# A change to a kernel

A Trainium2 kernel in raw Bass. Each change is traced through the code before it is run; then its result is given, and at the end why.

## The inputs

From the reference program:

~~~python
kernel_name = 'mk_adj_ffn_d1_adj_r2_3ca6a2'
_drawn_inputs = setup_inputs
def setup_inputs(seed: int=0):
    np.random.seed(seed)
    _w = jnp.asarray
    def _rec_inputs():
        import jax
        import jax.numpy as jnp
        _gk = jax.random.key(seed)
        x = -0.0002928 + 1 * jax.random.normal(jax.random.fold_in(_gk, 1), (128, 128, 128), jnp.float32)
        _a = jax.random.bernoulli(jax.random.fold_in(_gk, 2), 0.125, (128, 128))
        adj = _a.astype(jnp.int32)
        return (x, adj)
    x, adj = _rec_inputs()
    def _L0_gnn_setup():
        import jax, jax.numpy as jnp
        import numpy as np
        LEAKY_ALPHA = 0.2
        key = jax.random.key(seed)
        k1, k2, k3, k4 = jax.random.split(key, 4)
        B, N, Fin, Fout = (8, 1024, 128, 128)
        h = jax.random.normal(k1, (B, N, Fin), dtype=jnp.float32)
        adj = jax.random.randint(k2, (N, N), 0, 2, dtype=jnp.int32)
        W = jax.random.normal(k3, (Fin, Fout), dtype=jnp.float32) * (1.414 * (6.0 / (Fin + Fout)) ** 0.5)
        a = jax.random.normal(k4, (2 * Fout, 1), dtype=jnp.float32) * (1.414 * (6.0 / (2 * Fout + 1)) ** 0.5)
        return {'h': h, 'adj': adj, 'W': W, 'a': a}
    _L0_gnn_all = _L0_gnn_setup()
    _L0_gnn_in = {k: v for k, v in _L0_gnn_all.items() if k in ('W', 'a')}
    del _L0_gnn_all
    def _L0_ffn_setup():
        import jax, jax.numpy as jnp
        import numpy as np
        TOP_K = 2
        LN_EPS = 1e-05
        key = jax.random.key(seed)
        ks = jax.random.split(key, 8)
        B, S, D, E, H = (16, 512, 128, 8, 512)
        x = jax.random.normal(ks[0], (B, S, D), dtype=jnp.float32)
        Wr = jax.random.normal(ks[1], (D, E), dtype=jnp.float32) * 0.1
        br = jnp.zeros((E,), dtype=jnp.float32)
        ln_g = jnp.ones((E, D), dtype=jnp.float32)
        ln_b = jnp.zeros((E, D), dtype=jnp.float32)
        W1 = jax.random.normal(ks[2], (E, D, H), dtype=jnp.float32) * (1.0 / np.sqrt(D))
        b1 = jnp.zeros((E, H), dtype=jnp.float32)
        W2 = jax.random.normal(ks[3], (E, H, D), dtype=jnp.float32) * (1.0 / np.sqrt(H))
        b2 = jnp.zeros((E, D), dtype=jnp.float32)
        return {'x': x, 'Wr': Wr, 'br': br, 'ln_g': ln_g, 'ln_b': ln_b, 'W1': W1, 'b1': b1, 'W2': W2, 'b2': b2}
    _L0_ffn_all = _L0_ffn_setup()
    _L0_ffn_in = {k: v for k, v in _L0_ffn_all.items() if k in ('Wr', 'br', 'ln_g', 'ln_b', 'W1', 'b1', 'W2', 'b2')}
    del _L0_ffn_all
    return {'x': x, 'adj': adj, 'L0_gnn_W': _L0_gnn_in['W'], 'L0_gnn_a': _L0_gnn_in['a'], 'L0_ffn_Wr': _L0_ffn_in['Wr'], 'L0_ffn_br': _L0_ffn_in['br'], 'L0_ffn_ln_g': _L0_ffn_in['ln_g'], 'L0_ffn_ln_b': _L0_ffn_in['ln_b'], 'L0_ffn_W1': _L0_ffn_in['W1'], 'L0_ffn_b1': _L0_ffn_in['b1'], 'L0_ffn_W2': _L0_ffn_in['W2'], 'L0_ffn_b2': _L0_ffn_in['b2']}
def setup_inputs(seed=0):
    import zlib
    import numpy as np
    out = dict(_drawn_inputs(seed))
    spreads = {'L0_ffn_br': (0.0, 0.1),
     'L0_ffn_ln_g': (1.0, 0.2),
     'L0_ffn_ln_b': (0.0, 0.286),
     'L0_ffn_b1': (0.0, 0.288),
     'L0_ffn_b2': (0.0, 0.1)}
    factors = {}
    for name, (base, spread) in spreads.items():
        noise = np.random.default_rng([zlib.crc32(name.encode()), seed]).standard_normal(out[name].shape)
        drawn = base * np.exp(spread * noise) if base else spread * noise
        out[name] = jnp.asarray(drawn.astype(out[name].dtype))
    for name, factor in factors.items():
        out[name] = (out[name] * factor).astype(out[name].dtype)
    return out
~~~

## The kernel

This version passes the check below. Parts that the changes do not touch are left out, as marked.

~~~python
import concourse.bass as bass
from concourse import mybir
from contextlib import ExitStack
F32 = mybir.dt.float32
F16 = mybir.dt.float16
BF16 = mybir.dt.bfloat16
I32 = mybir.dt.int32
ALU = mybir.AluOpType
ACT = mybir.ActivationFunctionType
AXX = mybir.AxisListType.X
B, N, D = 128, 128, 128
E, H = 8, 512
HC = H // 128
GB = 4
NG = B // GB
CB = 8
BLK = 4 * GB
PAIRS = 2 * B * N
TP = 256
# ... lines 20 to 28 stand in the diff
def program(nc, x, adj, W, a, Wr, br, ln_g, ln_b, W1, b1, W2, b2, out):
    ctx = ExitStack()
    with ctx:
        def sb(name, shape, dt=F32):
            return ctx.enter_context(nc.sbuf_tensor(name, shape, dt))
        def sem(name):
            return ctx.enter_context(nc.semaphore(name))
        rows_d = nc.dram_tensor("rows_d", [E * CAP + TP, ROW], I32).ap()
        y_d = nc.dram_tensor("y_d", [PAIRS, D], F32).ap()
        ps = ctx.enter_context(nc.psum_tensor("ps", [128, 8, 512], F32))
        def bank(n):
            return ps[:, n, :].rearrange("p (b d) -> p b d", b=GB)
        ps_hT, ps_wh, ps_s, ps_pT, ps_att, ps_xT = (bank(n) for n in range(6))
        ps_l = ps[:, 6, 0:GB * E].rearrange("p (b e) -> p b e", e=E)
        ps_r = ps[:, 7, 0:BLK * E].rearrange("p (b e) -> p b e", e=E)
        ident = sb("ident", [128, 128])
        ident16 = sb("ident16", [128, 128], F16)
# ... lines 46 to 59 stand in the diff
        ident_b = sb("ident_b", [128, 128], BF16)
        w_gnn = sb("w_gnn", [128, 128])
        w_gnnT = sb("w_gnnT", [128, 128])
# ... lines 63 to 83 left out
        xhl = sb("xhl", [128, 4, GB, 2 * D], F16)
        st1 = sb("st1", [128, 2, GB, 6])
        mv1 = sb("mv1", [128, 2, GB, 2])
        nbias1 = sb("nbias1", [128, 2, GB])
        h = sb("h", [128, 2, GB, D])
        hT = sb("hT", [128, 2, GB, 128])
        wh = sb("wh", [128, 2, GB, D])
        e_sc = sb("e_sc", [128, 2, GB, 128])
# ... lines 92 to 95 left out
        pT = sb("pT", [128, 2, GB, 128])
        hp = sb("hp", [128, 2, GB, D])
        ex = sb("ex", [128, 2, GB, D])
# ... lines 99 to 104 stand in the diff
        nbias2 = sb("nbias2", [128, 2, GB])
        unsc = sb("unsc", [128, 2, GB])
        xn = sb("xn", [128, 2, GB, D])
        xnT = sb("xnT", [128, 2, GB, 128])
        lg = sb("lg", [128, BLK, E])
# ... lines 110 to 113 left out
        pick = sb("pick", [128, 2, BLK])
# ... lines 115 to 118 left out
        seen = sb("seen", [128, E])
        seen_b = sb("seen_b", [128, E], BF16)
        gap = sb("gap", [128, BLK])
        egap = sb("egap", [128, BLK])
# ... lines 123 to 142 stand in the diff
        s_cols = sem("s_cols")
        s_wT_T = sem("s_wT_T")
        s_wT = sem("s_wT")
# ... lines 146 to 148 left out
        s_prep = sem("s_prep")
# ... lines 150 to 155 left out
        s_b2_moved = sem("s_b2_moved")
        s_x_in = sem("s_x_in")
        s_veps_set = sem("s_veps_set")
# ... lines 159 to 165 stand in the diff
        s_hT = sem("s_hT")
        s_wh_ps = sem("s_wh_ps")
        s_wh = sem("s_wh")
        s_s_ps = sem("s_s_ps")
        s_relu = sem("s_relu")
        s_leaky = sem("s_leaky")
        s_nmx = sem("s_nmx")
        s_p = sem("s_p")
        s_pT_ps = sem("s_pT_ps")
        s_pT = sem("s_pT")
        s_att_ps = sem("s_att_ps")
        s_rsm = sem("s_rsm")
        s_rtot = sem("s_rtot")
        s_hp = sem("s_hp")
# ... lines 180 to 185 left out
        s_vq = sem("s_vq")
# ... lines 187 to 192 left out
        s_l_ps = sem("s_l_ps")
        s_l = sem("s_l")
        s_route = sem("s_route")
        s_gap = sem("s_gap")
        s_egap = sem("s_egap")
# ... lines 198 to 205 stand in the diff
        s_pads = sem("s_pads")
        s_rT_ps = sem("s_rT_ps")
        s_rT = sem("s_rT")
# ... lines 209 to 213 left out
        s_yw = sem("s_yw")
# ... lines 215 to 217 left out
        s_scat = [sem(f"s_scat{n}") for n in range(2)]
        s_rows_in = [sem(f"s_rows_in{n}") for n in range(RB)]
        s_y_out = [sem(f"s_y_out{n}") for n in range(YB)]
        s_y_in = [sem(f"s_y_in{n}") for n in range(2)]
        def since(n, first):
            return not isinstance(n, int) or n >= first
        class Chain:
            def __init__(self, eng, sem, base, steps):
                self.eng, self.sem, self.base, self.steps, self.n = eng, sem, base, steps, 0
            def __call__(self, ins):
                self.n += 1
                ins.then_inc(self.sem, 1)
                self.eng.wait_ge(self.sem, self.base + self.n)
            def end(self):
                assert self.n == self.steps, self.n
        def group(g):
            return not isinstance(g, int) or 0 <= g < NG
        def of(g, b=None):
# ... lines 236 to 249 stand in the diff
            return k == 1 and not (isinstance(s, int) and s < 5)
        TURNS_B = (NT - 2 - 2) // RB
        def phase_b(eng, slot):
# ... lines 253 to 259 left out
        def tile(t):
            return not isinstance(t, int) or 0 <= t < NT
# ... lines 262 to 279 left out
        def _(sp):
# ... lines 281 to 310 left out
            sp.wait_ge(s_b2_parts, 2)
            sp.dma_start(b2_hl[0:1, :], b2_h[:, :]).then_inc(s_b2_moved, 16)
            sp.dma_start(b2_hl[1:2, :], b2_l[:, :]).then_inc(s_b2_moved, 16)
            with sp.Fori(4, B // CB) as i:
                load_x(i)
            sp.wait_ge(s_tab, 1)
            for q in range(2):
                sp.wait_ge(s_scat[q], 128 * (NG // 2))
# ... lines 319 to 325 left out
            sp.wait_ge(s_pads, 16 * (E + 1))
            def load_rows(t, k):
                r = sp.value_load(tabs[0:1, bass.ds(t, 1)], min_val=0, max_val=E * CAP)
                sp.dma_start(row_in[:, k, :, :], rows_d[bass.ds(r, TP), :].rearrange("(c p) r -> p c r", p=128))\
                    .then_inc(s_rows_in[k], 16)
            for k in range(RB):
# ... lines 332 to 339 stand in the diff
                sp.wait_ge(s_y_out[q], 32 * NT // YB)
            yv = y_d.rearrange("(b n k) d -> n b (k d)", n=N, k=2)
            ov = out.rearrange("b n d -> n b d")
            def load_y(c, q):
                sp.dma_start(y_in(q), yv[:, bass.ds(c * CB, CB), :]).then_inc(s_y_in[q], 16)
            def store(c):
                sp.wait_ge(s_c_sum, c + 1)
                v = bass.ds(c * CB, CB)
                sp.dma_start(ov[:, v, :], x1[:, v, :]).then_inc(s_stored, 16)
# ... lines 349 to 354 left out
            for q in range(2):
                store(B // CB - 2 + q)
            sp.wait_ge(s_stored, 16 * (B // CB))
# ... lines 358 to 394 stand in the diff
                    pool.wait_ge(s_yw, s + 1)
                    pool.nop(nofuse=True)
# ... lines 397 to 410 stand in the diff
                    act.activation(w1h[:, e * H:(e + 1) * H], w_stage[:, 0, :], ACT.Copy,
# ... lines 412 to 421 stand in the diff
                    for b in range(GB):
# ... lines 423 to 429 stand in the diff
                        act.wait_ge(s_hT_ps, g - 1)
# ... lines 431 to 437 stand in the diff
                    act.activation(egap[:, :], gap[:, :], ACT.Exp).then_inc(s_egap, 1)
                g, q = s + 1, (k + 1) % 2
                if group(g):
                    act.wait_ge(s_pT_ps, g + 1)
                    if since(g, 2):
                        act.wait_ge(s_att_ps, g - 1)
                    act.copy(pT[:, q, :, :], ps_pT).then_inc(s_pT, 1)
                g, q = s - 1, (k - 1) % 2
                if group(g):
# ... lines 447 to 450 left out
                    act.nop(nofuse=True)
                    for b in range(GB):
# ... lines 453 to 489 stand in the diff
                t, q = s + 2, k % 2
                if tile(t):
                    act.wait_ge(s_rT_ps, t + 1)
                    if since(t, 2):
                        act.wait_ge(s_up_ps, t - 1)
                    act.copy(rT[:, q, :], ps_rT(q)).then_inc(s_rT, 1)
                t, q = s + 1, (k + 1) % 2
                if tile(t):
# ... lines 498 to 501 left out
                    for c in range(HC):
                        last = act.activation(hid(q)[:, c, :], ps_up(q)[:, c, :], ACT.Gelu,
                                              bias=b1c[:, bass.ds(e * HC + c, 1)], scale=1.0 / WS)
                    last.then_inc(s_gelu, 1)
# ... lines 506 to 528 stand in the diff
            prep(dve.tensor_tensor(mask_bias[:, :], mask_bias[:, :], ident[:, :], ALU.max))
            prep(dve.tensor_scalar(mask_bias[:, :], mask_bias[:, :], 1.0, -NEG, ALU.subtract, ALU.mult))
# ... lines 531 to 533 left out
            dve.memset(veps[:, :, :], 1.0).then_inc(s_veps_set, 1)
            dve.tensor_scalar(b2_h[:, :], b2_f[:, :], WS, None, ALU.mult).then_inc(s_b2_parts, 1)
            dve.wait_ge(s_b2_parts, 1)
            dve.scalar_tensor_tensor(b2_l[:, :], b2_f[:, :], WS, b2_h[:, :], ALU.mult, ALU.subtract).then_inc(s_b2_parts, 1)
            dve.wait_ge(s_cols_T, 1)
            dve.tensor_copy(cols[:, 0:50], ps[:, 0, 0:50]).then_inc(s_cols, 1)
            dve.wait_ge(s_cols, 1)
            dve.tensor_scalar(g_ws[:, :], cols[:, 32:40], WS, None, ALU.mult).then_inc(s_cols, 1)
            dve.wait_ge(s_wT_T, 1)
            dve.tensor_copy(w_gnnT[:, :], ps[:, 1, 0:128]).then_inc(s_wT, 1)
            dve.wait_ge(s_wa_mm, 1)
            dve.tensor_copy(br_rep[:, :], ps[:, 2, 2:2 + E])
            dve.tensor_copy(wa[:, :], ps[:, 2, 0:2]).then_inc(s_wa, 1)
# ... lines 547 to 549 left out
            def stats(g, q, st, s_stats):
                dve.nop(nofuse=True)
                for b in range(GB):
                    last = dve.bn_stats(st[:, q, b, :], x1_of(g, b))
                last.then_inc(s_stats, 1)
            def mean_variance(g, q, st, mv, s_stats, s_aggr):
                dve.wait_ge(s_stats, g + 1)
                dve.nop(nofuse=True)
                for b in range(GB):
                    last = dve.bn_aggr(mv[:, q, b, :], st[:, q, b, :])
                last.then_inc(s_aggr, 1)
            ALLE = [128, BLK, E]
            def picks(j, c):
                dve.wait_ge(s_l, j * 4 + 4)
                c(dve.tensor_tensor(lg[:, :, :], lg[:, :, :], spread(br_rep[:, :], ALLE, 1), ALU.add))
                for src, top, oh, n in ((lg, top1, oh1, 0), (lg2, top2, oh2, 1)):
# ... lines 566 to 571 left out
                    if n == 0:
                        c(dve.scalar_tensor_tensor(lg2[:, :, :], oh1[:, :, :], -3e38, lg[:, :, :], ALU.mult, ALU.add))
                        dve.tensor_copy(seen_b[:, :], seen[:, :]).then_inc(s_seen, 1)
                dve.tensor_tensor(both[:, :, :], oh1[:, :, :], oh2[:, :, :], ALU.add).then_inc(s_both, 1)
                dve.tensor_tensor(gap[:, :], top2[:, :], top1[:, :], ALU.subtract).then_inc(s_gap, 1)
            def places(j, c, k, ids_of):
                dve.wait_ge(s_both, j + 1)
                c(dve.tensor_reduce(blk_sum[:, :], both[:, :, :].rearrange("p b e -> p e b"), AXX, ALU.add))
                dve.tensor_tensor(seen[:, :], seen[:, :], blk_sum[:, :], ALU.add)
# ... lines 581 to 590 stand in the diff
                c(dve.tensor_tensor(lg2[:, :, :], rk[:, :, :], oh2[:, :, :], ALU.mult))
                dve.tensor_reduce(pos[:, 0, :], eq[:, :, :], AXX, ALU.add)
                c(dve.tensor_reduce(pos[:, 1, :], lg2[:, :, :], AXX, ALU.add))
            def rows(g, q, k):
# ... lines 595 to 607 stand in the diff
                    dve.scalar_tensor_tensor(w1l[:, v], w_stage[:, 0, :], g_ws[:, e:e + 1], w1h[:, v],
                                             ALU.mult, ALU.subtract).then_inc(s_w_lo, 1)
                    dve.wait_ge(s_w_hi, 2 * e + 2)
                    dve.scalar_tensor_tensor(w2l[:, v], w_stage[:, 1, :], WS, w2h[:, v],
                                             ALU.mult, ALU.subtract).then_inc(s_w_lo, 1)
                    if e == E - 1:
                        dve.wait_ge(s_b1_mm, E)
                        dve.tensor_tensor(b1c[:, :], ps[:, 7, 0:E * HC], cols[:, 0:E * HC], ALU.add).then_inc(s_b1c, 1)
                q, q1 = k % 2, (k + 1) % 2
                if group(s):
                    dve.wait_ge(s_p, s + 1)
                    dve.reciprocal(rsm[:, q, :], sm[:, q, :]).then_inc(s_rsm, 1)
                if group(s + 1):
                    dve.wait_ge(s_relu, s + 2)
# ... lines 622 to 656 stand in the diff
                if group(s):
# ... lines 658 to 666 stand in the diff
                                             ALU.max, ALU.add).then_inc(s_x1, 1)
                    dve.wait_ge(s_x1, s + 1)
# ... lines 669 to 674 left out
                if group(s):
                    mean_variance(s, q, st2, mv2, s_stats2, s_aggr2)
# ... lines 677 to 683 stand in the diff
                    c = Chain(dve, s_vq_chain, s * 3, 3)
                    c(dve.tensor_scalar(veps[:, q, GB:2 * GB], mv2[:, q, :, 1], EPS, None, ALU.add))
# ... lines 686 to 688 left out
                    dve.tensor_scalar(veps[:, q, 2 * GB:], veps[:, q, 2 * GB:], EPS, None, ALU.add).then_inc(s_vq, 1)
                if group(s - 1):
                    dve.wait_ge(s_xn_hi, s)
# ... lines 692 to 703 stand in the diff
            c(dve.tensor_scalar(jump[:, :], til[:, :], -float(TP), float(CAP), ALU.mult, ALU.add))
            c(dve.memset(ef[:, :], 0.0))
            c(dve.tensor_scalar(rf[:, :], tile_no[:, :], float(TP), None, ALU.mult))
            for e in range(1, E):
                c(dve.tensor_scalar(past[:, :], tile_no[:, :], t0[:, e:e + 1], None, ALU.is_ge))
                c(dve.tensor_tensor(ef[:, :], ef[:, :], past[:, :], ALU.add))
# ... lines 710 to 722 stand in the diff
                        dve.wait_ge(s_down_ps, t - 1)
                    dve.tensor_copy(hid_h(q), hid(q)).then_inc(s_hid_hi, 1)
                    dve.wait_ge(s_hid_hi, t + 1)
                    dve.tensor_tensor(hid_l(q), hid(q), hid_h(q), ALU.subtract).then_inc(s_hid_lo, 1)
            phase_b(dve, slot_b)
            with dve.Fori(0, B // CB // 2) as i:
                for q in range(2):
                    v = bass.ds(i * 2 * CB + q * CB, CB)
                    dve.wait_ge(s_y_in[q], i * 16 + 16)
                    dve.tensor_tensor(x1[:, v, :], x1[:, v, :], y_in(q)[:, :, 0:D], ALU.add).then_inc(s_c_half, 1)
                    dve.wait_ge(s_c_half, i * 2 + (q + 1))
                    dve.scalar_tensor_tensor(x1[:, v, :], x1[:, v, :], -1.0, y_in(q)[:, :, D:2 * D],
# ... lines 735 to 741 stand in the diff
            pe.wait_ge(s_cols, 1)
            pe.wait_ge(s_wT, 1)
            pe.matmul(ps[:, 2, 0:2], w_gnnT[:, :], cols[:, 48:50], start=True, stop=True)
            pe.matmul(ps[:, 2, 2:2 + E], ones_row[:, :], br_row[:, :], start=True, stop=True).then_inc(s_wa_mm, 1)
            pe.wait_ge(s_reps, 1)
            def transposes(dst, src, q):
                for b in range(GB):
# ... lines 749 to 782 stand in the diff
                    if since(g, 1):
                        pe.wait_ge(s_wh, g)
                    for b in range(GB):
                        last = pe.matmul(ps_wh[:, b, :], hT[:, q, b, :], w_gnn[:, :], start=True, stop=True)
                    last.then_inc(s_wh_ps, 1)
                    if since(g, 1):
                        pe.wait_ge(s_leaky, g)
                    pe.matmul(ps_s, ident_b[:, :], mask_b[:, :].unsqueeze(1).to_broadcast([128, GB, 128]),
                              start=True, stop=False)
                    pe.matmul(ps_s, wa2_rep[:, :], hT[:, q, :, :], start=False, stop=False)
# ... lines 793 to 798 stand in the diff
                    pe.wait_ge(s_b1c, 1)
                    if not (isinstance(j, int) and j == 0):
                        if since(j, 1):
                            pe.wait_ge(s_route, j * ROUTE)
# ... lines 803 to 808 left out
                    last = pe.matmul(ps_r, tri_b[:, :], both[:, :, :], start=False, stop=True)
                    last.then_inc(s_rank_ps, 1)
                g, q = s - 1, (k - 1) % 2
                if group(g):
# ... lines 813 to 817 left out
                    if since(g, 1):
                        pe.wait_ge(s_l, g)
                    for b in range(GB):
                        last = pe.matmul(ps_l[:, b, :], xnT[:, q, b, :], wr[:, :], start=True, stop=True)
                    last.then_inc(s_l_ps, 1)
            phase_a(pe, slot)
            pe.wait_ge(s_tab_chain, 1)
            pe.matmul(ps[:, 7, 0:E], ones_b[:, :], seen_b[:, :], start=True, stop=True).then_inc(s_cnt_ps, 1)
            pe.wait_ge(s_b2_moved, 32)
# ... lines 827 to 835 stand in the diff
                    pe.wait_ge(s_rows_in[kr], (t - kr) * (16 // RB) + 16)
                    if since(t, 2):
                        pe.wait_ge(s_rT, t - 1)
                    for part in range(2):
                        for c in range(2):
                            n = part * 2 + c
                            last = pe.transpose(ps_rT(q)[:, n * 128:(n + 1) * 128],
                                                row_in[:, kr, c, part * (D // 2):(part + 1) * (D // 2)].bitcast(F16), ident16[:, :])
# ... lines 844 to 850 stand in the diff
                    for c in range(HC):
                        v = bass.ds(e * H + c * 128, 128)
                        pe.matmul(ps_up(q)[:, c, :], w1h[:, v], rT[:, q, 0:TP], start=True, stop=False)
                        pe.matmul(ps_up(q)[:, c, :], w1h[:, v], rT[:, q, TP:], start=False, stop=False)
                        last = pe.matmul(ps_up(q)[:, c, :], w1l[:, v], rT[:, q, 0:TP], start=False, stop=True)
# ... lines 856 to 862 stand in the diff
                    pe.matmul(ps_y(q), ones2[:, :], b2_hl[:, bass.ds(e * D, D)].unsqueeze(1).to_broadcast([2, 2, D]),
                              start=True, stop=False)
                    for c in range(HC):
                        v = bass.ds(e * H + c * D, D)
                        for part, w in ((hid_h, w2h), (hid_l, w2h), (hid_h, w2l)):
                            for half in range(2):
                                last = pe.matmul(ps_y(q)[:, half, :], part(q)[:, c, half * 128:(half + 1) * 128], w[:, v],
                                                 start=False, stop=c == HC - 1 and w is w2l and half == 1)
                    last.then_inc(s_down_ps, 1)
# ... lines 872 to 893 left out
~~~

## The check

Each version is built for the chip and then run in the instruction-level simulator with its race detector on. The run must end, and the outputs must be finite and agree with the reference within bounds. A version can fail by a data race, a semaphore race, a deadlock, NaN or inf, wrong values, a read of memory that it has not written, or a refusal by the build. The simulator fills memory that was never written with NaN and refuses most reads of bytes that still belong to an earlier tile.

## Change 1, to the kernel above

~~~diff
--- before.py
+++ after.py
@@ -20,9 +20,10 @@
 NT = PAIRS // TP + E
 RB, YB = 8, 4
 CAP = B * N + TP
-ROW = D + 2
+META = 4
+ROW = D + META
 EPS = 1e-5
-ROUTE = 19
+ROUTE = 20
 SLOPE = 0.2
 NEG = -1e30
 WS = 64.0
@@ -46,14 +47,13 @@
         ones_b = sb("ones_b", [128, 128], BF16)
         tri_b = sb("tri_b", [128, 128], BF16)
         ones2 = sb("ones2", [2, 128], F16)
-        minus_half = sb("minus_half", [128, 3 * GB])
         rev = sb("rev", [128, E])
         ecap = sb("ecap", [128, E])
-        ids = sb("ids", [128, B, 2], I32)
+        ids = sb("ids", [128, B], I32)
         pad = sb("pad", [128, ROW], I32)
-        tile_no = sb("tile_no", [1, NT])
+        tile_no = sb("tile_no", [128, NT])
         iota_i = sb("iota_i", [128, 2 * E + NT], I32)
-        zero8 = sb("zero8", [1, E])
+        zero8 = sb("zero8", [128, E])
         adj_i = sb("adj_i", [128, 128], I32)
         mask_bias = sb("mask_bias", [128, 128])
         mask_b = sb("mask_b", [128, 128], BF16)
@@ -99,6 +99,9 @@
         st2 = sb("st2", [128, 2, GB, 6])
         mv2 = sb("mv2", [128, 2, GB, 2])
         veps = sb("veps", [128, 2, 3 * GB])
+        ln_v = sb("ln_v", [128, 3 * GB])
+        rinv0 = sb("rinv0", [128, 3 * GB])
+        newton = sb("newton", [128, 3 * GB])
         rinv = sb("rinv", [128, 2, 3 * GB])
         rec2 = sb("rec2", [128, 2, GB])
         rtot = sb("rtot", [128, 2, GB])
@@ -123,20 +126,24 @@
         den = sb("den", [128, BLK])
         rk = sb("rk", [128, BLK, E])
         pos = sb("pos", [128, 2, BLK])
-        meta = sb("meta", [128, 2, BLK, 2], I32)
-        row_out = sb("row_out", [128, 2, 2, GB, ROW], I32)
+        meta = sb("meta", [128, BLK, META])
+        row_out = sb("row_out", [128, 2, GB, ROW], I32)
         idx = sb("idx", [128, 2, 2 * GB], I32)
-        til_i = sb("til_i", [1, E], I32)
-        til = sb("til", [1, E])
-        t0 = sb("t0", [1, E + 1])
-        jump = sb("jump", [1, E])
-        past = sb("past", [1, NT])
-        rf = sb("rf", [1, NT])
-        ef = sb("ef", [1, NT])
+        til_i = sb("til_i", [128, E], I32)
+        til = sb("til", [128, E])
+        t0 = sb("t0", [128, E + 1])
+        jump = sb("jump", [128, E])
+        past = sb("past", [128, NT])
+        rf = sb("rf", [128, NT])
+        ef = sb("ef", [128, NT])
+        code = sb("code", [128, NT])
         tabs = sb("tabs", [1, 2 * NT + E], I32)
         row_in = sb("row_in", [128, RB, 2, ROW], I32)
         rT = sb("rT", [128, 2, 2 * TP], F16)
         yw = sb("yw", [128, YB, 2, D])
+        is_first = sb("is_first", [128, 2])
+        w_sel = sb("w_sel", [128, RB, 2])
+        y_idx = sb("y_idx", [128, RB, 2], I32)
         s_const = sem("s_const")
         s_w_rows = sem("s_w_rows")
         s_cols_T = sem("s_cols_T")
@@ -159,7 +166,11 @@
         s_stats1 = sem("s_stats1")
         s_aggr1 = sem("s_aggr1")
         s_veps1 = sem("s_veps1")
+        s_ln = sem("s_ln")
+        s_rinv0 = sem("s_rinv0")
+        s_newton = sem("s_newton")
         s_rinv = sem("s_rinv")
+        s_sel = sem("s_sel")
         s_nbias1 = sem("s_nbias1")
         s_h = sem("s_h")
         s_hT_ps = sem("s_hT_ps")
@@ -198,8 +209,7 @@
         s_both = sem("s_both")
         s_seen = sem("s_seen")
         s_rank_ps = sem("s_rank_ps")
-        s_rows1 = sem("s_rows1")
-        s_rows2 = sem("s_rows2")
+        s_rows = sem("s_rows")
         s_cnt_ps = sem("s_cnt_ps")
         s_tab_chain = sem("s_tab_chain")
         s_tab = sem("s_tab")
@@ -236,14 +246,14 @@
             return bass.ds(g * GB, GB) if b is None else bass.ds(g * GB + b, 1)
         def x1_of(g, b):
             return x1[:, of(g, b), :].rearrange("p a d -> p (a d)")
-        LOOP_A = 9
-        TURNS_A = (NG - 3 - LOOP_A) // 4
+        LOOP_A = 8
+        TURNS_A = (NG - 4 - LOOP_A) // 4
         def phase_a(eng, slot):
-            for s in range(-3, LOOP_A):
+            for s in range(-4, LOOP_A):
                 slot(s, s % 4, (s - 5) // 4)
             with eng.Fori(0, TURNS_A) as i:
                 for k in range(4):
-                    slot(i * 4 + (LOOP_A + k), (LOOP_A + k) % 4, i + (LOOP_A - 5) // 4)
+                    slot(i * 4 + (LOOP_A + k), (LOOP_A + k) % 4, i + (LOOP_A - 4) // 4)
             for s in range(LOOP_A + 4 * TURNS_A, NG + 5):
                 slot(s, s % 4, (s - 5) // 4)
         def routes(s, k):
@@ -332,8 +342,7 @@
                 load_rows(k, k)
             with sp.Fori(1, NT // RB) as i:
                 for k in range(RB):
-                    sp.wait_ge(s_rT_ps, i * RB + (k - RB + 1))
-                    sp.wait_ge(s_yw, i * RB + (k - RB + 1))
+                    sp.wait_ge(s_sel, i * (3 * RB) + 3 * (k - RB + 1))
                     sp.wait_ge(s_y_out[k % YB], i * (32 * RB // YB) + (k // YB - 1) * 32)
                     load_rows(i * RB + k, k)
             for q in range(YB):
@@ -358,37 +367,29 @@
         @block.gpsimd
         def _(pool):
             for t, v in ((ident, 0.0), (tri_b, 1.0), (ones_b, 1.0), (ones2, 1.0), (ones_row, 1.0),
-                         (minus_half, -0.5), (seen, 0.0), (zero8, 0.0)):
+                         (seen, 0.0), (zero8, 0.0)):
                 pool.memset(t[:, :], v).then_inc(s_const, 1)
             pool.memset(pad[:, 0:D], 0).then_inc(s_const, 1)
-            pool.memset(pad[:, D:D + 1], PAIRS).then_inc(s_const, 1)
+            pool.memset(pad[:, D:D + 1].bitcast(F32), PAIRS + 1.0).then_inc(s_const, 1)
             pool.memset(pad[:, D + 1:ROW], 0).then_inc(s_const, 1)
-            pool.iota(ids[:, :, :], pattern=[[2 * N, B], [1, 2]], base=0, channel_multiplier=2).then_inc(s_const, 1)
+            pool.iota(ids[:, :], pattern=[[2 * N, B]], base=1, channel_multiplier=2).then_inc(s_const, 1)
             pool.iota(iota_i[:, 0:E], pattern=[[-1, E]], base=E, channel_multiplier=0).then_inc(s_const, 1)
             pool.iota(iota_i[:, E:2 * E], pattern=[[CAP, E]], base=0, channel_multiplier=0).then_inc(s_const, 1)
             pool.iota(iota_i[:, 2 * E:], pattern=[[1, NT]], base=0, channel_multiplier=0).then_inc(s_const, 1)
-            pool.wait_ge(s_const, 15)
+            pool.wait_ge(s_const, 14)
             pool.affine_select(out=ident[:, :], in_=ident[:, :], compare_op=ALU.not_equal, fill=1.0, base=0,
                                pattern=[[-1, 128]], channel_multiplier=1).then_inc(s_const, 1)
             pool.affine_select(out=tri_b[:, :], in_=tri_b[:, :], compare_op=ALU.is_gt, fill=0.0, base=0,
                                pattern=[[1, 128]], channel_multiplier=-1).then_inc(s_const, 1)
             def slot(s, k, j):
-                if group(s) or group(s + 3):
-                    pool.wait_ge(s_veps_set, 1)
-                    if group(s + 3):
-                        pool.wait_ge(s_veps1, s + 4)
-                    if group(s):
-                        pool.wait_ge(s_vq, s + 1)
-                    pool.tensor_tensor(rinv[:, k % 2, :], veps[:, k % 2, :], minus_half[:, :], ALU.pow).then_inc(s_rinv, 1)
                 g, q = s - 5, (k - 5) % 2
                 if group(g):
-                    pool.wait_ge(s_rows1, g + 1)
-                    pool.wait_ge(s_rows2, g + 1)
+                    pool.wait_ge(s_rows, g + 1)
                     pool.nop(nofuse=True)
                     for n in range(2 * GB):
                         pool.indirect_dma_start(
                             rows_d[:, :], bass.IndirectOffsetOnAxis(ap=idx[:, q, n:n + 1], axis=0),
-                            row_out[:, q, n // GB, n % GB, :], None).then_inc(s_scat[q], 16)
+                            row_out[:, q, n % GB, :], None).then_inc(s_scat[q], 16)
             phase_a(pool, slot)
             def slot_b(s, k):
                 if tile(s) and not (isinstance(s, int) and s < 0):
@@ -397,14 +398,14 @@
                     for c in range(2):
                         pool.indirect_dma_start(
                             y_d[:, :],
-                            bass.IndirectOffsetOnAxis(ap=row_in[:, k, c, D:D + 1], axis=0),
+                            bass.IndirectOffsetOnAxis(ap=y_idx[:, k, c:c + 1], axis=0),
                             yw[:, k % YB, c, :], None, bounds_check=PAIRS - 1,
                             oob_is_err=False).then_inc(s_y_out[k % YB], 16)
             phase_b(pool, slot_b)
         @block.scalar
         def _(act):
             def slot(s, k, j):
-                if isinstance(s, int) and s + 3 < E:
+                if isinstance(s, int) and 0 <= s + 3 < E:
                     e = s + 3
                     act.wait_ge(s_cols, 2)
                     act.wait_ge(s_w_staged, 16 * (2 * e + 1))
@@ -412,10 +413,30 @@
                                    scale=g_ws[:, e:e + 1]).then_inc(s_w_hi, 1)
                     act.wait_ge(s_w_staged, 16 * (2 * e + 2))
                     act.activation(w2h[:, e * H:(e + 1) * H], w_stage[:, 1, :], ACT.Copy, scale=WS).then_inc(s_w_hi, 1)
+                if group(s + 3) or group(s - 1):
+                    if group(s + 3):
+                        act.wait_ge(s_veps1, s + 4)
+                    if group(s - 1):
+                        act.wait_ge(s_vq, s)
+                    act.activation(ln_v[:, :], veps[:, (k + 1) % 2, :], ACT.Ln).then_inc(s_ln, 1)
+                    act.wait_ge(s_ln, s + 4)
+                    act.activation(rinv0[:, :], ln_v[:, :], ACT.Exp, scale=-0.5).then_inc(s_rinv0, 1)
+                g, q = s + 2, k % 2
+                if group(g):
+                    act.wait_ge(s_wh_ps, g + 1)
+                    if since(g, 2):
+                        act.wait_ge(s_att_ps, g - 1)
+                    act.copy(wh[:, q, :, :], ps_wh).then_inc(s_wh, 1)
                 g, q = s, k % 2
                 if group(g):
                     act.wait_ge(s_hp, g + 1)
                     act.activation(ex[:, q, :, :], hp[:, q, :, :], ACT.Exp).then_inc(s_ex, 1)
+                g, q = s + 2, k % 2
+                if group(g):
+                    act.wait_ge(s_s_ps, g + 1)
+                    if since(g, 2):
+                        act.wait_ge(s_leaky, g - 1)
+                    act.activation(e_sc[:, q, :, :], ps_s, ACT.Relu, scale=SLOPE - 1.0).then_inc(s_relu, 1)
                 g, q = s + 1, (k + 1) % 2
                 if group(g):
                     act.wait_ge(s_nmx, g + 1)
@@ -423,7 +444,7 @@
                         last = act.activation(p[:, q, b, :], p[:, q, b, :], ACT.Exp, bias=nmx[:, q, b:b + 1],
                                               accum_out=sm[:, q, b:b + 1])
                     last.then_inc(s_p, 1)
-                g, q = s + 2, k % 2
+                g, q = s + 3, (k + 3) % 2
                 if group(g):
                     act.wait_ge(s_nbias1, g + 1)
                     if since(g, 2):
@@ -431,7 +452,7 @@
                     act.nop(nofuse=True)
                     for b in range(GB):
                         last = act.activation(h[:, q, b, :], x1_of(g, b), ACT.Identity, bias=nbias1[:, q, b:b + 1],
-                                              scale=rinv[:, 1 - q, b:b + 1])
+                                              scale=rinv[:, q, b:b + 1])
                     last.then_inc(s_h, 1)
                 if routes(s, k):
                     act.wait_ge(s_gap, j + 1)
@@ -453,37 +474,18 @@
                         last = act.activation(xn[:, q, b, :], x1_of(g, b), ACT.Identity, bias=nbias2[:, q, b:b + 1],
                                               scale=rtot[:, q, b:b + 1])
                     last.then_inc(s_xn, 1)
-                g, q = s + 2, k % 2
+                g, q = s + 3, (k + 3) % 2
                 if group(g):
                     act.wait_ge(s_hT_ps, g + 1)
                     if since(g, 2):
                         act.wait_ge(s_s_ps, g - 1)
                     act.copy(hT[:, q, :, :], ps_hT).then_inc(s_hT, 1)
-                g, q = s - 5, (k - 5) % 2
-                if group(g):
-                    if since(g, 2):
-                        act.wait_ge(s_scat[q], (g - q) * 64)
-                    act.wait_ge(s_rows1, g + 1)
-                    act.copy(row_out[:, q, 1, :, 0:D].bitcast(F16),
-                             row_out[:, q, 0, :, 0:D].bitcast(F16)).then_inc(s_rows2, 1)
-                g, q = s + 2, k % 2
-                if group(g):
-                    act.wait_ge(s_wh_ps, g + 1)
-                    if since(g, 2):
-                        act.wait_ge(s_att_ps, g - 1)
-                    act.copy(wh[:, q, :, :], ps_wh).then_inc(s_wh, 1)
                 g, q = s - 1, (k - 1) % 2
                 if group(g):
                     act.wait_ge(s_xT_ps, g + 1)
                     if since(g, 2):
                         act.wait_ge(s_l_ps, g - 1)
                     act.copy(xnT[:, q, :, :], ps_xT).then_inc(s_xT, 1)
-                g, q = s + 2, k % 2
-                if group(g):
-                    act.wait_ge(s_s_ps, g + 1)
-                    if since(g, 2):
-                        act.wait_ge(s_leaky, g - 1)
-                    act.activation(e_sc[:, q, :, :], ps_s, ACT.Relu, scale=SLOPE - 1.0).then_inc(s_relu, 1)
             phase_a(act, slot)
             act.wait_ge(s_tab, 1)
             def slot_b(s, k):
@@ -506,23 +508,24 @@
                 t, q = s, k % 2
                 if tile(t):
                     act.wait_ge(s_down_ps, t + 1)
+                    act.wait_ge(s_sel, 3 * t + 3)
                     r = k % YB
                     if since(t, YB):
                         act.wait_ge(s_y_out[r], (t - r) * (32 // YB))
                     for c in range(2):
                         last = act.activation(yw[:, r, c, :], ps_y(q)[:, c, :], ACT.Copy,
-                                              scale=row_in[:, k, c, D + 1:ROW].bitcast(F32))
+                                              scale=w_sel[:, k, c:c + 1])
                     last.then_inc(s_yw, 1)
             phase_b(act, slot_b)
         @block.vector
         def _(dve):
             def spread(ap, shape, dim):
                 return ap.unsqueeze(dim).to_broadcast(shape)
-            dve.wait_ge(s_const, 17)
+            dve.wait_ge(s_const, 16)
             dve.tensor_copy(ident16[:, :], ident[:, :])
             dve.tensor_copy(rev[:, :], iota_i[:, 0:E])
             dve.tensor_copy(ecap[:, :], iota_i[:, E:2 * E])
-            dve.tensor_copy(tile_no[:, :], iota_i[0:1, 2 * E:]).then_inc(s_prep, 1)
+            dve.tensor_copy(tile_no[:, :], iota_i[:, 2 * E:]).then_inc(s_prep, 1)
             dve.wait_ge(s_w_rows, 16 * 9)
             prep = Chain(dve, s_prep, 1, 4)
             prep(dve.tensor_scalar(mask_bias[:, :], adj_i[:, :], 0.0, None, ALU.is_gt))
@@ -581,10 +584,11 @@
                 dve.wait_ge(s_egap, j + 1)
                 c(dve.tensor_scalar(den[:, :], egap[:, :], 1.0, None, ALU.add))
                 c(dve.reciprocal(den[:, :], den[:, :]))
-                c(dve.tensor_scalar(meta[:, 0, :, 1].bitcast(F32), den[:, :], 1.0 / WS, None, ALU.mult))
-                dve.tensor_tensor(meta[:, 1, :, 1].bitcast(F32), meta[:, 0, :, 1].bitcast(F32), egap[:, :], ALU.mult)
-                for n in range(2):
-                    dve.tensor_copy(meta[:, n, :, 0], ids[:, ids_of, n])
+                c(dve.tensor_scalar(den[:, :], den[:, :], 1.0 / WS, None, ALU.mult))
+                c(dve.tensor_tensor(meta[:, :, 3], den[:, :], egap[:, :], ALU.mult))
+                dve.tensor_tensor(meta[:, :, 2], den[:, :], meta[:, :, 3], ALU.subtract)
+                dve.tensor_copy(meta[:, :, 1], pick[:, 0, :])
+                dve.tensor_copy(meta[:, :, 0], ids[:, ids_of])
                 dve.wait_ge(s_rank_ps, j + 1)
                 c(dve.tensor_tensor(rk[:, :, :], ps_r, spread(ecap[:, :], ALLE, 1), ALU.add))
                 dve.tensor_tensor(eq[:, :, :], rk[:, :, :], oh1[:, :, :], ALU.mult)
@@ -595,13 +599,12 @@
                 if since(g, 2):
                     dve.wait_ge(s_scat[q], (g - q) * 64)
                 dve.wait_ge(s_xn_lo, g + 1)
-                dve.tensor_copy(row_out[:, q, 0, :, 0:D].bitcast(F16), xhl[:, k, :, :])
-                for n in range(2):
-                    dve.tensor_copy(row_out[:, q, n, :, D:ROW], meta[:, n, k * GB:(k + 1) * GB, :])
+                dve.tensor_copy(row_out[:, q, :, 0:D].bitcast(F16), xhl[:, k, :, :])
+                dve.tensor_copy(row_out[:, q, :, D:ROW].bitcast(F32), meta[:, k * GB:(k + 1) * GB, :])
                 dve.tensor_copy(idx[:, q, :].rearrange("p (n b) -> p n b", n=2),
-                                pos[:, :, k * GB:(k + 1) * GB]).then_inc(s_rows1, 1)
+                                pos[:, :, k * GB:(k + 1) * GB]).then_inc(s_rows, 1)
             def slot(s, k, j):
-                if isinstance(s, int) and s + 3 < E:
+                if isinstance(s, int) and 0 <= s + 3 < E:
                     e = s + 3
                     v = slice(e * H, (e + 1) * H)
                     dve.wait_ge(s_w_hi, 2 * e + 1)
@@ -622,35 +625,47 @@
                     if since(s, 1):
                         dve.wait_ge(s_pT_ps, s)
                     dve.tensor_tensor(p[:, q1, :, :], ps_s, e_sc[:, q1, :, :], ALU.add).then_inc(s_leaky, 1)
+                norms = group(s + 3) or group(s - 1)
+                if norms:
+                    dve.wait_ge(s_rinv0, s + 4)
+                    dve.tensor_tensor(newton[:, :], rinv0[:, :], rinv0[:, :], ALU.mult).then_inc(s_newton, 1)
                 if group(s):
                     dve.wait_ge(s_rsm, s + 1)
                     dve.wait_ge(s_att_ps, s + 1)
                     dve.tensor_tensor(hp[:, q, :, :], ps_att, spread(rsm[:, q, :], [128, GB, D], 2),
                                       ALU.mult).then_inc(s_hp, 1)
+                if norms:
+                    dve.wait_ge(s_newton, 2 * s + 7)
+                    dve.scalar_tensor_tensor(newton[:, :], newton[:, :], -0.5, veps[:, q1, :],
+                                             ALU.mult, ALU.mult).then_inc(s_newton, 1)
                 if group(s + 1):
                     dve.wait_ge(s_leaky, s + 2)
                     dve.tensor_reduce(nmx[:, q1, :], p[:, q1, :, :], AXX, ALU.max, negate=True).then_inc(s_nmx, 1)
-                if group(s + 2) or group(s - 1):
-                    dve.wait_ge(s_rinv, s + 3)
-                if group(s + 2):
-                    dve.scalar_tensor_tensor(nbias1[:, q, :], mv1[:, q, :, 0], -1.0, rinv[:, q1, 0:GB],
+                if norms:
+                    dve.wait_ge(s_newton, 2 * s + 8)
+                    dve.scalar_tensor_tensor(rinv[:, q1, :], newton[:, :], 1.5, rinv0[:, :],
+                                             ALU.add, ALU.mult).then_inc(s_rinv, 1)
+                if group(s + 4):
+                    dve.wait_ge(s_x_in, (s + 4 - q) * 8 + 16)
+                    stats(s + 4, q, st1, s_stats1)
+                if norms:
+                    dve.wait_ge(s_rinv, s + 4)
+                if group(s + 3):
+                    dve.scalar_tensor_tensor(nbias1[:, q1, :], mv1[:, q1, :, 0], -1.0, rinv[:, q1, 0:GB],
                                              ALU.mult, ALU.mult).then_inc(s_nbias1, 1)
                 if group(s - 1):
                     dve.tensor_tensor(rtot[:, q1, :], rinv[:, q1, GB:2 * GB], rinv[:, q1, 2 * GB:], ALU.mult).then_inc(s_rtot, 1)
                     dve.tensor_tensor(unsc[:, q1, :], veps[:, q1, 2 * GB:], rinv[:, q1, 2 * GB:], ALU.mult)
-                if group(s + 3):
-                    dve.wait_ge(s_x_in, (s + 3 - q1) * 8 + 16)
-                    stats(s + 3, q1, st1, s_stats1)
+                if group(s - 2):
+                    dve.wait_ge(s_l_ps, s - 1)
+                    dve.tensor_tensor(lg[:, (k + 2) % 4 * GB:((k + 2) % 4 + 1) * GB, :], ps_l,
+                                      spread(unsc[:, q, :], [128, GB, E], 2), ALU.mult).then_inc(s_l, 1)
                 if group(s - 1):
                     dve.wait_ge(s_rtot, s)
                     dve.scalar_tensor_tensor(nbias2[:, q1, :], mv2[:, q1, :, 0], -1.0, rtot[:, q1, :],
                                              ALU.mult, ALU.mult).then_inc(s_scales, 1)
-                if group(s - 2):
-                    dve.wait_ge(s_l_ps, s - 1)
-                    dve.tensor_tensor(lg[:, (k + 2) % 4 * GB:((k + 2) % 4 + 1) * GB, :], ps_l,
-                                      spread(unsc[:, q, :], [128, GB, E], 2), ALU.mult).then_inc(s_l, 1)
-                if group(s + 3):
-                    mean_variance(s + 3, q1, st1, mv1, s_stats1, s_aggr1)
+                if group(s + 4):
+                    mean_variance(s + 4, q, st1, mv1, s_stats1, s_aggr1)
                 if routes(s, k):
                     c = Chain(dve, s_route, j * ROUTE, ROUTE)
                     picks(j, c)
@@ -658,9 +673,9 @@
                     dve.wait_ge(s_ex, s + 1)
                     dve.scalar_tensor_tensor(x1[:, of(s), :], ex[:, q, :, :], 1.0, x1[:, of(s), :],
                                              ALU.min, ALU.add).then_inc(s_elu, 1)
-                if group(s + 3):
-                    dve.wait_ge(s_aggr1, s + 4)
-                    dve.tensor_scalar(veps[:, q, 0:GB], mv1[:, q1, :, 1], EPS, None, ALU.add).then_inc(s_veps1, 1)
+                if group(s + 4):
+                    dve.wait_ge(s_aggr1, s + 5)
+                    dve.tensor_scalar(veps[:, q, 0:GB], mv1[:, q, :, 1], EPS, None, ALU.add).then_inc(s_veps1, 1)
                 if group(s):
                     dve.wait_ge(s_elu, s + 1)
                     dve.scalar_tensor_tensor(x1[:, of(s), :], hp[:, q, :, :], 0.0, x1[:, of(s), :],
@@ -677,7 +692,7 @@
                 if group(s - 1):
                     dve.wait_ge(s_xn, s)
                     if since(s, 5):
-                        dve.wait_ge(s_rows1, s - 4)
+                        dve.wait_ge(s_rows, s - 4)
                     dve.tensor_copy(xhl[:, (k + 3) % 4, :, 0:D], xn[:, q1, :, :]).then_inc(s_xn_hi, 1)
                 if group(s):
                     dve.wait_ge(s_aggr2, s + 1)
@@ -692,12 +707,12 @@
                     dve.tensor_tensor(xhl[:, (k + 3) % 4, :, D:2 * D], xn[:, q1, :, :], xhl[:, (k + 3) % 4, :, 0:D],
                                       ALU.subtract).then_inc(s_xn_lo, 1)
             phase_a(dve, slot)
-            c = Chain(dve, s_tab_chain, 0, 34)
+            c = Chain(dve, s_tab_chain, 0, 33)
             c(dve.tensor_copy(seen_b[:, :], seen[:, :]))
             dve.wait_ge(s_cnt_ps, 1)
             dve.memset(t0[:, 0:1], 0.0)
             dve.tensor_copy(tabs[:, 2 * NT:], ps[0:1, 7, 0:E])
-            c(dve.tensor_scalar(til_i[:, :], ps[0:1, 7, 0:E], TP - 1.0, None, ALU.add))
+            c(dve.tensor_scalar(til_i[:, :], ps[:, 7, 0:E], TP - 1.0, None, ALU.add))
             c(dve.tensor_scalar(til_i[:, :], til_i[:, :], TP.bit_length() - 1, None, ALU.logical_shift_right))
             c(dve.tensor_copy(til[:, :], til_i[:, :]))
             c(dve.tensor_tensor_scan(t0[:, 1:], til[:, :], zero8[:, :], 0.0, ALU.add, ALU.add))
@@ -710,13 +725,23 @@
                 c(dve.scalar_tensor_tensor(rf[:, :], past[:, :], jump[:, e - 1:e], rf[:, :], ALU.mult, ALU.add))
             c(dve.tensor_scalar(past[:, :], tile_no[:, :], t0[:, E:E + 1], None, ALU.is_lt))
             c(dve.scalar_tensor_tensor(rf[:, :], rf[:, :], -float(E * CAP), past[:, :], ALU.add, ALU.mult))
-            c(dve.tensor_scalar(tabs[:, 0:NT], rf[:, :], float(E * CAP), None, ALU.add))
-            c(dve.tensor_copy(tabs[:, NT:2 * NT], ef[:, :]))
-            c(dve.memset(past[:, :], 0.0))
+            c(dve.tensor_scalar(tabs[:, 0:NT], rf[0:1, :], float(E * CAP), None, ALU.add))
+            c(dve.tensor_scalar(code[:, :], ef[:, :], -1.0, float(E), ALU.mult, ALU.add))
             c.end()
-            dve.memset(past[:, :], 0.0).then_inc(s_tab, 1)
+            dve.tensor_copy(tabs[:, NT:2 * NT], ef[0:1, :]).then_inc(s_tab, 1)
             def slot_b(s, k):
-                t, q = s + 1, (k + 1) % 2
+                t, q, kr = s + 1, (k + 1) % 2, (k + 1) % RB
+                if tile(t):
+                    meta_in = row_in[:, kr, :, D:ROW].bitcast(F32)
+                    dve.wait_ge(s_rT_ps, t + 1)
+                    dve.nop(nofuse=True)
+                    dve.tensor_scalar(is_first[:, :], meta_in[:, :, 1], code[:, bass.ds(t, 1)], None,
+                                      ALU.is_equal).then_inc(s_sel, 1)
+                    dve.wait_ge(s_sel, 3 * t + 1)
+                    dve.tensor_tensor(y_idx[:, kr, :], meta_in[:, :, 0], is_first[:, :], ALU.subtract)
+                    dve.tensor_tensor(w_sel[:, kr, :], meta_in[:, :, 2], is_first[:, :], ALU.mult).then_inc(s_sel, 1)
+                    dve.wait_ge(s_sel, 3 * t + 2)
+                    dve.tensor_tensor(w_sel[:, kr, :], w_sel[:, kr, :], meta_in[:, :, 3], ALU.add).then_inc(s_sel, 1)
                 if tile(t):
                     dve.wait_ge(s_gelu, t + 1)
                     if since(t, 2):
@@ -735,7 +760,7 @@
                                              ALU.add, ALU.add).then_inc(s_c_sum, 1)
         @block.tensor
         def _(pe):
-            pe.wait_ge(s_const, 17)
+            pe.wait_ge(s_const, 16)
             pe.wait_ge(s_w_rows, 16 * 9)
             pe.transpose(ps[:, 0, 0:50], small_rows[0:50, :], ident[0:50, 0:50]).then_inc(s_cols_T, 1)
             pe.transpose(ps[:, 1, 0:128], w_gnn[:, :], ident[:, :]).then_inc(s_wT_T, 1)
@@ -749,34 +774,13 @@
                     last = pe.transpose(dst[:, b, :], src[:, q, b, :], ident[:, :])
                 return last
             def slot(s, k, j):
-                if isinstance(s, int) and s + 3 < E:
+                if isinstance(s, int) and 0 <= s + 3 < E:
                     e = s + 3
                     pe.wait_ge(s_w_staged, 16 * (2 * e + 1))
                     for c in range(HC):
                         last = pe.matmul(ps[:, 7, e * HC + c:e * HC + c + 1], w_stage[:, 0, c * 128:(c + 1) * 128],
                                          cols[:, 40 + e:41 + e], start=True, stop=True)
                     last.then_inc(s_b1_mm, 1)
-                g, q = s + 1, (k + 1) % 2
-                if group(g):
-                    pe.wait_ge(s_p, g + 1)
-                    if since(g, 1):
-                        pe.wait_ge(s_pT, g)
-                    transposes(ps_pT, p, q).then_inc(s_pT_ps, 1)
-                g, q = s + 2, k % 2
-                if group(g):
-                    pe.wait_ge(s_h, g + 1)
-                    if since(g, 1):
-                        pe.wait_ge(s_hT, g)
-                    transposes(ps_hT, h, q).then_inc(s_hT_ps, 1)
-                g, q = s + 1, (k + 1) % 2
-                if group(g):
-                    pe.wait_ge(s_pT, g + 1)
-                    pe.wait_ge(s_wh, g + 1)
-                    if since(g, 1):
-                        pe.wait_ge(s_hp, g)
-                    for b in range(GB):
-                        last = pe.matmul(ps_att[:, b, :], pT[:, q, b, :], wh[:, q, b, :], start=True, stop=True)
-                    last.then_inc(s_att_ps, 1)
                 g, q = s + 2, k % 2
                 if group(g):
                     pe.wait_ge(s_hT, g + 1)
@@ -793,6 +797,27 @@
                     for b in range(GB):
                         last = pe.matmul(ps_s[:, b, :], hT[:, q, b, :], wa1_rep[:, :], start=False, stop=b == GB - 1)
                     last.then_inc(s_s_ps, 1)
+                g, q = s + 1, (k + 1) % 2
+                if group(g):
+                    pe.wait_ge(s_p, g + 1)
+                    if since(g, 1):
+                        pe.wait_ge(s_pT, g)
+                    transposes(ps_pT, p, q).then_inc(s_pT_ps, 1)
+                g, q = s + 3, (k + 3) % 2
+                if group(g):
+                    pe.wait_ge(s_h, g + 1)
+                    if since(g, 1):
+                        pe.wait_ge(s_hT, g)
+                    transposes(ps_hT, h, q).then_inc(s_hT_ps, 1)
+                g, q = s + 1, (k + 1) % 2
+                if group(g):
+                    pe.wait_ge(s_pT, g + 1)
+                    pe.wait_ge(s_wh, g + 1)
+                    if since(g, 1):
+                        pe.wait_ge(s_hp, g)
+                    for b in range(GB):
+                        last = pe.matmul(ps_att[:, b, :], pT[:, q, b, :], wh[:, q, b, :], start=True, stop=True)
+                    last.then_inc(s_att_ps, 1)
                 if routes(s, k):
                     pe.wait_ge(s_seen, j + 1)
                     pe.wait_ge(s_both, j + 1)
@@ -827,9 +852,12 @@
             pe.wait_ge(s_tab, 1)
             expert_of = {}
             def expert(t, k):
-                if k not in expert_of:
-                    expert_of[k] = pe.value_load(tabs[0:1, bass.ds(t + NT, 1)], min_val=0, max_val=E - 1)
-                return expert_of.pop(k)
+                e = expert_of.get(k)
+                if e is None:
+                    e = pe.value_load(tabs[0:1, bass.ds(t + NT, 1)], min_val=0, max_val=E - 1)
+                expert_of.clear()
+                expert_of[k] = e
+                return e
             def slot_b(s, k):
                 t, q, kr = s + 2, k % 2, (k + 2) % RB
                 if tile(t):
@@ -844,7 +872,7 @@
                     last.then_inc(s_rT_ps, 1)
                 t, q = s + 1, (k + 1) % 2
                 if tile(t):
-                    e = pe.value_load(tabs[0:1, bass.ds(t + NT, 1)], min_val=0, max_val=E - 1)
+                    e = expert(t, (k + 1) % RB)
                     pe.wait_ge(s_rT, t + 1)
                     if since(t, 2):
                         pe.wait_ge(s_gelu, t - 1)
@@ -856,7 +884,7 @@
                     last.then_inc(s_up_ps, 1)
                 t, q = s, k % 2
                 if tile(t):
-                    e = pe.value_load(tabs[0:1, bass.ds(t + NT, 1)], min_val=0, max_val=E - 1)
+                    e = expert(t, k)
                     pe.wait_ge(s_hid_lo, t + 1)
                     if since(t, 2):
                         pe.wait_ge(s_yw, t - 1)
~~~

### Trace

1. The diff in order.
 - Constants: `META = 4`, `ROW` 132, `ROUTE` 20.
 - Buffers: `minus_half` goes; `ids` is [128,B]; the table tensors grow to 128 partitions; `ln_v`, `rinv0`, `newton`, `code`, `is_first`, `w_sel`, `y_idx` are new; `meta` and `row_out` are reshaped.
 - Semaphores: `s_ln`, `s_rinv0`, `s_newton`, `s_sel` are new; `s_rows` replaces two.
 - `phase_a` starts at -4, with `LOOP_A` 8.
 - SP: `load_rows` waits on `s_sel`.
 - Pool: constants, the power op removed, both scatters changed.
 - ACT: Ln/Exp added, wh and relu earlier, h and hT one group ahead, row copy removed.
 - DVE: metadata, Newton step, stats at s+4, table chain 33, selection in `slot_b`.
 - PE: wh/score block first, hT at s+3, `expert` rewritten.

2. Loop bounds. `TURNS_A = (32-4-8)//4 = 5`, so the loop covers s=8..27 and the tail 28..36. In the loop s+4 reaches 31 and s-5 starts at 3, so every group is valid. `j` is `i + 1`. At s=8 the plain formula gives 0, but `j` serves only under `routes`, where k==1: s=9 gives 1. The tail gives s=29, j=6 and s=33, j=7. Eight blocks result.

3. Constants. Seven memsets, three pad memsets and four iotas make 14, then two selects make 16. The waits `s_const, 14` and `16` match. Any wait on `s_const` in SP's omitted lines cannot be seen.

4. Is all of `veps` written before Ln? At s=-4, q=0, DVE writes `veps[:, 0, 0:GB]`, increment 1. At s=-3 ACT waits for 1 and reads all 12 columns of half 0. The remaining columns come from `dve.memset(veps[:, :, :], 1.0)`, earlier on DVE's strict FIFO, with self-waits such as `s_b2_parts, 1` between. The values are 1.0. At s=8 ACT reads half 1, written in slot 7 for groups 11 and 7, and waits for `s_veps1` 12 and `s_vq` 8. Both match. At s=32 only `s_vq` 32 applies, and the first columns are old but finite.

5. Reuse in that path. `norms` holds for s=-3..32 without gaps, so the counts are `s_ln`, `s_rinv0`, `s_rinv` = s+4 and `s_newton` = 2s+7, then 2s+8. At s=-3 they are 1, 1, 1 and 1, 2. `rinv0` is single: ACT overwrites it in slot s after `s_veps1 >= s+4`, which DVE raises in slot s-1 after its own `s_rinv` wait. For s≥29 `s_vq` plays that part. DVE rewrites `veps[q]` in slot s after `s_rinv0 >= s+4`, hence after slot s-1's Ln. `rinv[q1]` and `nbias1[q1]` were read by ACT in slot s-2, before slot s's Exp on the same FIFO. The arithmetic is (1.5 - 0.5·v·r²)·r, the Newton step.

6. Could the new order deadlock? In slot s:
 - PE's wh product needs hT(s+2) from ACT's slot s-1.
 - Its scores need `s_leaky >= s+2`, which DVE raises early in slot s from relu(s+1), ACT slot s-1.
 - ACT's wh and relu then follow; ex(s) needs `s_hp`, which needs only Exp of slot s and attention(s) of PE slot s-1.
 - h(s+3) needs `nbias1` from DVE slot s, which needs nothing later from ACT.
 - PE transposes p, then h; attention needs pT, which ACT copies before hT.
 - On route slots ACT waits for `s_gap`; DVE reaches it after lg(s-2), from PE slot s-1.
 
 No cycle appears.

7. Buffers moved by a group or within the slot. h(s+3) overwrites h(s+1) after `s_hT_ps >= s+2`. hT(s+3) overwrites hT(s+1) after `s_s_ps >= s+2`. wh(s+2) overwrites wh(s) after `s_att_ps >= s+1`. Bank 0 waits for `s_hT >= s+3`, bank 1 for `s_wh >= s+2`, bank 2 for leaky(s+1), which itself waited for relu. Each line names the last reader.

8. Inputs one slot earlier. Group 0 waits for `s_x_in` 16 and group 7 (s=3) for 64. Group 8 at s=4 waits for 80, from SP's later loop. Weight work for e=7 comes first in slot 4 and does not depend on that wait, so SP can reach the load. SP's staging lines are left out.

9. Metadata. In `places` the old chained operations before the rank wait were four and are now five, so `ROUTE` 20 agrees. `meta[..., 3]` is chained before `meta[..., 2]` reads it. The two copies are followed by a chained `rk` operation on the same engine, so `rows` finds them complete. `row_out` reuse waits for `(g-q)*64`: g=2 gives 128, eight DMAs of 16. `xhl` reuse waits for `s_rows >= s-4`, group s-5. Pool's two halves use different idx columns and one row, as intended.

10. Are the ids and weights right? `ids` is 2·token+1, and subtracting `is_first` gives 2·token for the first choice. The weight is (w1-w2)·is_first + w2. The lines filling `pick` are left out; `rev` is E-e and `code` is E-ef, which fits them. Pad rows carry 0.0 there, while `code` is 1..8, so the id stays 32769, above `PAIRS - 1`, and the write is skipped.

11. Table chain: eight operations before the loop, 21 in it, four after: 33. The counts in bank 7 come from 128 columns of `ones_b`, so reading `ps[:, 7, 0:E]` on all partitions reads written bytes. `zero8`, `tile_no` and `t0[:, 0:1]` are written on 128 partitions. `tabs` still takes `[0:1]` slices.

12. Selection in phase B. Tile t raises `s_sel` to 3t+1, 3t+2, 3t+3. DVE waits for `s_rT_ps >= t+1`; PE had waited for the row DMA. SP for t=8, i=1, k=0 waits for 24-21=3, tile 0's selection, and `s_y_out[0]` 64-32=32, tile 0's scatter. For t=135, i=16, k=7: 384 = 3·128, tile 127. Thus `row_in` is free. `y_idx[kr]` and `w_sel[kr]` are also free, because DVE's rewrite follows that load. ACT waits for `s_sel` 3t+3 before scaling, and Pool's `s_yw` wait carries the unsignalled `y_idx` write.

13. Can `expert` return a stale register? Slot s asks for key k+1, clears, then asks for key k and clears. The next slot asks for k+2, then k+1. No key repeats consecutively, loop edge included, so every call loads afresh.

14. Space: `row_out` shrinks by 4096 bytes and `ids` by 512; the additions stay under 1.5 KiB.

15. Weighing. No suspicion led to a failure. The riskiest new access is the reuse of `y_idx` and `w_sel` against Pool's scatter and ACT's scaling eight tiles back, closed by SP's `s_y_out` wait ahead of `load_rows`. What remains is the omitted lines. The forecast is a pass.

Verdict before the run: it passes the check (chance of passing: 85 in 100).

### Result

The version passed the check.

## Why change 1 passed

A near version deadlocked:

~~~text
DeadlockException: Deadlock detected!
simulate(): machine quiescent with 42 timeline(s) still parked — deadlock:
  core 0 I-1279: parked on SemWait { wait: SyncWait { sync_type: semaphore, id: 127, ant_name: Some("s_nbias1"), wait_mode: sem_ge_imm, wait_value: Some(1), wait_reg: None }, receive_overhead_ns: 4 }
  core 0 I-3190: parked on SemWait { wait: SyncWait { sync_type: semaphore, id: 124, ant_name: Some("s_newton"), wait_mode: sem_ge_imm, wait_value: Some(3), wait_reg: None }, receive_overhead_ns: 7 }
[cut]
~~~

From that version to this one:

~~~diff
--- before.py
+++ after.py
@@ -636,5 +636,5 @@
                                       ALU.mult).then_inc(s_hp, 1)
                 if norms:
-                    dve.wait_ge(s_newton, 2 * s + 9)
+                    dve.wait_ge(s_newton, 2 * s + 7)
                     dve.scalar_tensor_tensor(newton[:, :], newton[:, :], -0.5, veps[:, q1, :],
                                              ALU.mult, ALU.mult).then_inc(s_newton, 1)
@@ -643,5 +643,5 @@
                     dve.tensor_reduce(nmx[:, q1, :], p[:, q1, :, :], AXX, ALU.max, negate=True).then_inc(s_nmx, 1)
                 if norms:
-                    dve.wait_ge(s_newton, 2 * s + 10)
+                    dve.wait_ge(s_newton, 2 * s + 8)
                     dve.scalar_tensor_tensor(rinv[:, q1, :], newton[:, :], 1.5, rinv0[:, :],
                                              ALU.add, ALU.mult).then_inc(s_rinv, 1)
~~~

The easiest place to break is the count on `s_newton`, which DVE both raises and waits on. From `s=-3` to `s=32` each slot raises it twice: the squaring of `rinv0` makes it 2s+7, and the multiply by `veps` makes it 2s+8. At `s=-3` these are 1 and 2. `dve.wait_ge(s_newton, 2 * s + 7)` and `dve.wait_ge(s_newton, 2 * s + 8)` ask for exactly those values. Each waits for the producer just issued, so `newton` is complete before it is read, and neither asks for an increment that lies behind the wait.

The near version waited for 2s+9 and 2s+10. At `s=-3` the first of these is 3, while only one increment has been issued; the second comes from the instruction behind the wait on the same queue. The message shows this as `s_newton` with `wait_value: Some(3)`. The parked `s_nbias1` wait for 1 is ACT's for group 0, since `nbias1` is written after `rinv`, which DVE never reached.

The deciding rule comes from the code and the message: an in-order queue cannot pass a wait whose missing increment only a later instruction of that queue gives. The Trainium skill's VectorE page adds that the DRAIN does not make a same-engine read-after-write safe, so on trn2 too these waits matter in the slots where no other DVE op stands between the pair, such as `s=-3`.

The trace in hindsight. The forecast was right. Step 5 decided it: it counted `s_newton` as 2s+7 and then 2s+8, with 1 and 2 at s=-3, and these are exactly the values that the near version missed. Step 15 named the reuse of `y_idx` and `w_sel` as the riskiest access instead; its closure in step 12 recounts correctly (3 and 32 for tile 8, 384 for tile 135). Step 10 leaned on left-out lines for `pick`, step 8 on the left-out staging lines and step 3 on possible `s_const` waits in SP. The pass settles these for the simulator run only; a run on the chip is not run.

To carry over. Where a change adds a chain in which one engine waits on its own semaphore, count the increments issued before each wait at the first slot: the target must reach the producer that is read and must not pass the increments already issued, since a higher one hangs the queue where only that queue raises the semaphore.
